# A change to a kernel

A Trainium2 kernel in raw Bass. Each change is traced through the code before it is run; then its result is given, and at the end why.

## The inputs

The reference program's inputs, by name, type and shape:

~~~text
L0_attn_x: float32 [8, 512, 128]
L0_attn_Wq: float32 [128, 1024]
L0_attn_Wk: float32 [128, 1024]
L0_attn_Wv: float32 [128, 1024]
L0_attn_pre_proj: float32 [16, 16]
L0_attn_post_proj: float32 [16, 16]
L0_attn_mem_k: float32 [16, 16, 64]
L0_attn_mem_v: float32 [16, 16, 64]
L0_attn_Wo: float32 [1024, 128]
L0_attn_bo: float32 [128]
L0_ffn_W1: float32 [8, 128, 256]
L0_ffn_b1: float32 [8, 256]
L0_ffn_W3: float32 [8, 128, 256]
L0_ffn_b3: float32 [8, 256]
L0_ffn_W2: float32 [8, 256, 128]
L0_ffn_b2: float32 [8, 128]
L0_ffn_Wg: float32 [128, 8]
L0_ffn_bg: float32 [8]
L0_ffn_Wf: float32 [128, 128]
L0_ffn_bf: float32 [128]
L1_attn_norm_w: float32 [128]
L1_attn_norm_b: float32 [128]
L1_attn_qkv_w: float32 [384, 128]
L1_attn_qkv_b: float32 [384]
L1_attn_proj_w: float32 [128, 128]
L1_attn_proj_b: float32 [128]
L1_ffn_Wr: float32 [128, 8]
L1_ffn_W1: float32 [8, 128, 512]
L1_ffn_b1: float32 [8, 512]
L1_ffn_W2: float32 [8, 512, 128]
L1_ffn_b2: float32 [8, 128]
~~~

## The kernel

This version passes the check below. Parts that the changes do not touch are left out, as marked.

~~~python
import itertools
from contextlib import ExitStack
import numpy as np
import concourse.bass as bass
from concourse import mybir
F32 = mybir.dt.float32
F32R = mybir.dt.float32r
U32 = mybir.dt.uint32
BF16 = mybir.dt.bfloat16
ALU = mybir.AluOpType
ACT = mybir.ActivationFunctionType
AX = mybir.AxisListType
P = 128
B, T, C = 8, 512, 128
NT = T // P
H, DH, NM = 16, 64, 16
HC = H * DH // P
NIT = H // 2
# ... lines 19 to 30 left out
KEYS = NM + T
UNITS = 2 * NT
BLOCKS = B * NT
TILES0 = 2 * B * NT + E0
SLOTS0 = TILES0 * P
# ... lines 36 to 41 stand in the diff
assert C == P and NS * P == ROWS_E and E1 == B and TILES0 % NT == 0
class Signal:
    def __init__(self, sem, per_row, preset=0):
        self.sem, self.per_row, self.preset = sem, per_row, preset
    def at(self, b, n):
        return b * self.per_row + (n + self.preset)
def build(nc, x, Wq, Wk, Wv, pre, post, mem_k, mem_v, Wo, bo, W1, b1, W3, b3, W2, b2, Wg, bg, Wf, bf,
          norm_w, norm_b, qkv_w, qkv_b, proj_w, proj_b, Wr, V1, c1, V2, c2, out, x0_slots, y0_slots, x_slots, y_slots):
    with ExitStack() as ctx:
        def sb(name, shape, dt=F32):
            return ctx.enter_context(nc.sbuf_tensor(name, shape, dt))
# ... lines 53 to 56 left out
        sc = ps("sc", [P, 5, 512])
        tr = ps("tr", [P, 512])
# ... lines 59 to 62 left out
        g_all = sb("g_all", [P, NIT, 2, NM])
# ... lines 64 to 77 left out
        ident_h = sb("ident_h", [P, P], BF16)
        causal = sb("causal", [P, P], BF16)
        before = sb("before", [P, P], BF16)
# ... lines 81 to 93 left out
        fb = sb("fb", [P, 7168])
        b13_b = fb[:, 0:4096].rearrange("p (e n) -> p e n", e=E0)
        w2f = fb[:, 4096:6144].rearrange("p (e m c) -> p e m c", e=E0, m=2)
        b2f_b = fb[:, 6144:7168].rearrange("p (e c) -> p e c", e=E0)
        scaled = fb[:, 0:4096].rearrange("p (c k n) -> p c k n", c=HC, k=4)
        v2 = fb[:, 0:4096].rearrange("p (e m c) -> p e m c", e=E1, m=HM1)
        xg = [fb[:, 5120 + 384 * i:5504 + 384 * i].rearrange("p (s c) -> p s c", c=C) for i in range(2)]
        c2_b = fb[:, 4096:5120].rearrange("p (e c) -> p e c", e=E1)
# ... lines 102 to 122 left out
        p0_pick = sb("p0_pick", [P, B, PICKS])
        take0 = sb("take0", [P, B, PICKS], U32)
        tile_e = sb("tile_e", [1, TILES0], mybir.dt.int32)
        x_hl = sb("x_hl", [P, 2, T], F32R)
# ... lines 127 to 140 stand in the diff
        sg = sb("sg", [P, NT, C])
        xn1T = sb("xn1T", [P, T])
        lg1 = sb("lg1", [P, NT, E1])
# ... lines 144 to 150 left out
        at = sb("at", [P, 4, PICKS])
# ... lines 152 to 161 left out
        k_flat = k_hl[:, :, :, :].rearrange("p a k n -> p (a k n)")
# ... lines 163 to 169 left out
        cmp0 = [fb[:, 4096 + 1024 * i:4096 + 1024 * (i + 1)].rearrange("p (b i j) -> p b i j", i=E0, j=E0) for i in range(2)]
        chosen0 = sb("chosen0", [P, BLOCKS, E0], BF16)
        ids0 = fb[:, 6144:6656].rearrange("p (i b) -> p i b", b=2 * BLOCKS)
        pk0 = fb[:, 6656:6912].rearrange("p (b e) -> p b e", e=E0)
        pm0 = fb[:, 6912:7168].rearrange("p (b e) -> p b e", e=E0)
# ... lines 175 to 286 left out
        mem_kept = sig("mem_kept", NIT * UNITS, 4)
        g_ready = [sig("g0_ready", NIT), sig("g1_ready", NIT)]
# ... lines 289 to 291 left out
        sc_ready = sig("sc_ready", NIT * UNITS)
        top_done = sig("top_done", NIT * UNITS)
        nmax_ready = sig("nmax_ready", NIT * UNITS)
        exp_done = sig("exp_done", NIT * UNITS)
        kept_ready = sig("kept_ready", NIT * UNITS, 4)
        rden_ready = sig("rden_ready", NIT * UNITS)
        attn_ready = sig("attn_ready", NIT * UNITS, 4)
        tr_ready = sig("tr_ready", NIT * UNITS, 4)
        attnT_ready = sig("attnT_ready", NIT * UNITS, 1)
# ... lines 301 to 364 left out
        out_ready = sig0("out_ready")
        stored = sem("stored")
        block = ctx.enter_context(nc.Block())
# ... lines 368 to 383 stand in the diff
            if name == "values1" and it < 0:
                return 0
            if name == "values1":
# ... lines 387 to 390 left out
        def misc_left(b, it, name):
            return misc_free.sem, misc_free.at(b, entry(name, it))
# ... lines 393 to 398 left out
        def c_bank(i):
            return sa[:, :] if i % 2 == 0 else bank(4)
# ... lines 401 to 412 left out
        def _(sp):
# ... lines 414 to 422 left out
            for dst, src in ((wg[:, :], Wg), (bg_b[:, :], row(bg).partition_broadcast(P))):
                sp.dma_start(dst, src).then_inc(loaded_v, 16)
            for dst, src in ((pre_col, pre), (wqT, Wq), (wkT, Wk)):
                if dst is pre_col:
                    for half in range(2):
                        sp.dma_start(pre_col[half * DH:(half + 1) * DH], heads_by_half(src, half)).then_inc(loaded_m, 16)
                else:
                    sp.dma_start(dst, src).then_inc(loaded_m, 16)
            sp.dma_start(ht[:, 0, 0:HC * NM].rearrange("p (c m) -> p c m", c=HC), mem_k).then_inc(loaded_n, 16)
            for h in range(P // NM):
                sp.dma_start(pre_row[h * NM:(h + 1) * NM], pre.rearrange("(g h) k -> h g k", g=2)[h:h + 1].to_broadcast(
                    [NM, 2, H])).then_inc(loaded_n, 16)
# ... lines 435 to 447 left out
            for dst, src in small:
                sp.dma_start(dst, src).then_inc(loaded_s, 16)
# ... lines 450 to 527 left out
        def _(pool):
# ... lines 529 to 583 left out
            for d in range(DUOS0):
# ... lines 585 to 588 left out
                pool.tensor_tensor(hu0[d % 2].rearrange("p (j n) -> p j n", j=2), hb0[d % 2][:, :, 0:HID0],
                                   hb0[d % 2][:, :, HID0:2 * HID0], ALU.mult).then_inc(hu0_ready, 1)
# ... lines 591 to 595 left out
            def split(dst, src):
                n = next(casts)
                pool.tensor_copy(dst[0], src).then_inc(cast_done, 1)
                pool.wait_ge(cast_done, n)
                return pool.tensor_tensor(dst[1], src, dst[0], ALU.subtract)
            def split_m(it, k):
                split([mt_hl[:, it, k, w, :] for w in range(2)], mt_all[:, it, k, :]).then_inc(mt_split, 1)
            def split_v1(e):
                split([v1_hl(e, w) for w in range(2)], v1[e]).then_inc(v1_split.sem, 1)
            def next_g(it, k):
                pool.tensor_copy(k_hl[:, :, k, 0:NM], g_hl[:, it % NIT, k, :, :]).then_inc(g_ready[k].sem, 1)
# ... lines 607 to 619 left out
            def picks(b):
# ... lines 621 to 632 left out
                pool.tensor_tensor(as_picks(1), pick[:, :, :, :], each(pos[:, :, :]), ALU.mult)
                pool.tensor_tensor(picked[:, 2, :, :], pick[:, :, :, :].rearrange("p k t e -> p (k t) e"),
                                   e_base[:, :].unsqueeze(1).to_broadcast([P, PICKS, E1]), ALU.mult)
# ... lines 636 to 644 left out
                pool.tensor_scalar(at[:, 1, :], of_pick[:, 1, :], float(CAP) - 0.5, THROWN, ALU.is_ge, ALU.mult)
# ... lines 646 to 649 left out
                pool.tensor_tensor(p_pick[:, bass.ds(b - 1, 1), :].rearrange("p o n -> p (o n)"), of_pick[:, 0, :], at[:, 2, :], ALU.mult)
# ... lines 651 to 666 left out
            def root1(b):
                pool.wait_ge(var1_ready.sem, var1_ready.at(b - 1, 1))
                pool.tensor_tensor(rstd1[:, bass.ds(b - 1, 1), :].rearrange("p o n -> p (o n)"),
                                   veps1[:, bass.ds(b - 1, 1), :].rearrange("p o n -> p (o n)"),
# ... lines 671 to 689 stand in the diff
                    normalise(b, v + 1, v)
                def gather0(n):
                    pool.indirect_dma_start(
                        out=y0_pick[:, n // NT, n % NT, :], out_offset=None, in_=y0_slots,
                        in_offset=bass.IndirectOffsetOnAxis(ap=put0[:, n:n + 1], axis=0)).then_inc(y0_taken.sem, 16)
                routing = picks(b) if tail else None
                for it in range(NIT):
# ... lines 697 to 704 stand in the diff
                                pool.wait_ge(v_in, 16 * (2 * E1 + 1))
                            if e >= 4:
                                n = it * UNITS if it < NIT - 1 else it * UNITS + 5
                                pool.wait_ge(sc_ready.sem, sc_ready.at(b, n))
                            split_v1(e)
                        if u == 0:
                            pool.wait_ge(sc_ready.sem, sc_ready.at(b, it * UNITS))
                            pool.nop(nofuse=True)
                            next_g(it, 1)
                        if u == 4 and not (last and it == NIT - 1):
                            pool.wait_ge(sc_ready.sem, sc_ready.at(b, it * UNITS + 4))
                            pool.nop(nofuse=True)
                            next_g(it + 1, 0)
                        if it == 0 and u == 7:
                            if tail:
# ... lines 720 to 725 left out
                        if tail and it == 1 and u == 2:
                            root(b)
                        if tail and (it, u) == (3, 1):
                            root1(b)
                        if tail and (it, u) in ((5, 5), (5, 6), (5, 7), (6, 0), (6, 1)):
                            next(routing)
                        if tail and (it, u) in SCATTER_AT:
# ... lines 733 to 740 left out
            for _ in picks(B):
# ... lines 742 to 757 left out
        def _(act):
            def copied(dst, src, stage, scale=1.0):
                act.wait_ge(su_pe, stage)
                act.activation(dst, src, ACT.Copy, scale=scale).then_inc(su_act, 1)
            def folds(first, dst):
                with act.Fori(0, 2) as i:
                    for j in range(2):
                        act.wait_ge(chunk_read.sem, (2 * HC) * i + ((first + j + 2) * HC))
                        act.activation(dst[:, bass.ds(4 * i + 2 * j, 2), :, :].rearrange("p a k c -> p (a k c)"),
                                       bank(j), ACT.Copy).then_inc(fold_copied.sem, 1)
# ... lines 768 to 774 left out
            for r in range(B):
# ... lines 776 to 780 left out
                act.activation(xn0T[r % 2], (tr, sa)[r % 2][:, :], ACT.Copy).then_inc(xn0T_ready, 1)
            for i in range(2):
                half = slice(16 * i, 16 * i + 16)
                act.wait_ge(logit0_ready, i + 1)
                act.activation(pr0[:, half, :], lg0[:, half, :], ACT.Exp).then_inc(gexp0_done, 1)
# ... lines 786 to 803 left out
            for e in range(E0):
                act.activation(w13_hl[:, e, 0, :], raw13[:, e, :], ACT.Copy).then_inc(w13_high, 1)
            def high0(q):
# ... lines 807 to 809 left out
                act.activation(x0T_hl[q % 2][0], tr[:, :], ACT.Copy).then_inc(x0T_high, 1)
# ... lines 811 to 815 left out
            def turned0(d):
# ... lines 817 to 819 left out
                act.activation(hh0T[d % 2], sa[:, :], ACT.Copy).then_inc(hh0T_ready, 1)
            def y0_out(q):
# ... lines 822 to 824 left out
                act.activation(y0_sb[q % 2], mbs[q % 2], ACT.Copy).then_inc(y0_copied, 1)
# ... lines 826 to 835 left out
            def evacuate(b, it, name, dst):
                act.wait_ge(*misc_done(b, it, name))
                return act.activation(dst, mb[:, :], ACT.Copy)
            def x_turned(b):
                act.wait_ge(xnT_ps.sem, xnT_ps.at(b, 1))
                act.activation(xnT[:, :], tr[:, :], ACT.Copy).then_inc(xnT_ready.sem, 1)
            def x_highs(b):
                act.wait_ge(xnT_ready.sem, xnT_ready.at(b, 1))
                act.wait_ge(sc_ready.sem, sc_ready.at(b, 0))
                act.activation(x_hl[:, 0, :], xnT[:, :], ACT.Copy).then_inc(x_high.sem, 1)
# ... lines 846 to 860 stand in the diff
            def row_tail(b):
                mem_turned(b - 1, 1)
                yield
                act.wait_ge(s0_ready.sem, s0_ready.at(b - 1, 1))
                act.activation(y0_pick[:, 0, :, :].rearrange("p t c -> p (t c)"), sa[:, :], ACT.Copy).then_inc(sa_read.sem, 1)
                yield
                act.wait_ge(xn1T_ps.sem, xn1T_ps.at(b - 1, 1))
                act.activation(xn1T[:, :], tr[:, :], ACT.Copy).then_inc(xn1T_ready.sem, 1)
                yield
                act.wait_ge(logit_ps.sem, logit_ps.at(b - 1, 1))
                act.activation(lg1[:, :, :], tr[:, 0:NT * E1].rearrange("p (t e) -> p t e", t=NT), ACT.Copy
# ... lines 872 to 874 left out
                act.activation(pr1[:, :, :], lg1[:, :, :], ACT.Exp).then_inc(gexp_done.sem, 1)
                yield
                act.wait_ge(pos_ps.sem, pos_ps.at(b - 1, 1))
                act.activation(pos[:, :, :].rearrange("p t e -> p (t e)"), tr[:, 0:NT * E1], ACT.Copy
# ... lines 879 to 881 left out
            def row(b, tail, last=False):
                rest = row_tail(b) if tail else None
                if tail:
                    turned(b, -2, -3)
                keys(b, 0, 0)
                if tail:
                    turned(b, -1, -2)
                for it in range(NIT):
                    for u in range(UNITS):
                        v = it * UNITS + u
                        if it == 0 and u < 3:
                            if u == 0 and tail:
                                turned(b, 0, -1)
                        else:
                            turned(b, v - 2, v - 3)
# ... lines 897 to 908 stand in the diff
                            x_turned(b + 1)
                        if tail:
                            for _ in range(ACT_TAIL.get((it, u), 0)):
# ... lines 912 to 925 left out
            def high(n):
                act.wait_ge(xg_turned.sem, n + 1)
                act.activation(xT_hl[n % 2][0], tr[:, 0:HALF], ACT.Copy).then_inc(xT_ready.sem, 1)
            def relu(n, m):
# ... lines 930 to 932 left out
                act.activation(hid[n % 2][m], bank(m)[:, 0:HALF], ACT.Relu, bias=c1c[:, n % E1, m:m + 1]
                               ).then_inc(up_act.sem, 1)
            def evacuate_c(i):
                name, r = stage(i)
                if name == "turn":
                    act.wait_ge(hT_ps.sem, r + 1)
                    act.activation(hnT[r % 2], c_bank(i), ACT.Copy).then_inc(hT_ready.sem, 1)
                if name == "v":
                    act.wait_ge(v_ps.sem, r + 1)
                    act.activation(vT[r % 2], c_bank(i), ACT.Identity, bias=v_bias[:, 0:1]).then_inc(vT_ready.sem, 1)
                if name == "cw":
                    act.wait_ge(cmax_ready.sem, r + 1)
                    act.activation(cw[:, r % 2, :], c_bank(i)[:, 0:C], ACT.Exp, bias=cmax[:, r % 2:r % 2 + 1],
                                   scale=float(1.0 / np.sqrt(T))).then_inc(cexp_done.sem, 1)
                if name == "cwT":
                    act.wait_ge(cwT_ps.sem, r + 1)
                    act.activation(cwT[:, r % 2, :], c_bank(i)[:, 0:C], ACT.Copy).then_inc(cwT_ready.sem, 1)
                if name == "apply":
                    act.wait_ge(aT_ps.sem, r + 1)
                    act.activation(aT[r % 2], c_bank(i), ACT.Copy).then_inc(aT_ready.sem, 1)
# ... lines 953 to 957 left out
            def hnorm(r):
                if r >= 2:
                    act.wait_ge(hT_ps.sem, r - 1)
                for t in range(NT):
                    ins = act.activation(hn[r % 2][:, t, :], xn_all[:, r, t * C:(t + 1) * C], ACT.Identity,
                                         bias=nbias1[:, r, t:t + 1], scale=rstd1[:, r, t:t + 1])
# ... lines 964 to 979 left out
            for n in range(UNITS_E):
# ... lines 981 to 998 left out
                if n == 1:
                    next(rest)
                    act.wait_ge(xn1_ready.sem, xn1_ready.at(B - 1, 1))
                    act.activation(xn_all[:, B - 1, :], flat(xn1), ACT.Copy).then_inc(xn1_kept.sem, 16)
# ... lines 1003 to 1011 left out
        def _(dve):
            for s in (chunk_read, fold_copied):
                dve.memset(den[:, 0:1], 0.0).then_inc(s.sem, s.preset)
# ... lines 1015 to 1038 left out
            def top2(pr, lg, rank, red_, a, b_, ties, n, exps):
# ... lines 1040 to 1050 left out
                other = pr.unsqueeze(2).to_broadcast([P, n, E0, E0])
# ... lines 1052 to 1122 left out
            def scale_chunks(first, src, col):
                with dve.Fori(0, 2) as i:
                    for j in range(2):
                        for c in range(HC):
                            dve.wait_ge(chunk_read.sem, (2 * HC) * i + ((first + j) * HC + c + 1))
                            dve.nop(nofuse=True)
                            dve.tensor_tensor(scaled[:, c, :, :], src[:, c, :].unsqueeze(1).to_broadcast([P, 4, C]),
                                              col[:, c, bass.ds(8 * i + 4 * j, 4)].unsqueeze(2).to_broadcast([P, 4, C]),
                                              ALU.mult).then_inc(chunk_ready, 1)
# ... lines 1132 to 1148 left out
            dve.tensor_scalar(qkvT[:, :, :].rearrange("p a c -> p (a c)"), qkv_raw, norm_w_col, None, ALU.mult)
            dve.drain()
            for s in (mem_kept, kept_ready, attn_ready, tr_ready, attnT_ready, av_done):
                dve.memset(den[:, 0:1], 0.0).then_inc(s.sem, s.preset)
                dve.drain()
            dve.memset(den[:, 1:2], 0.0).then_inc(su_done, 1)
            def low0(q):
                dve.wait_ge(x0T_high, q + 1)
                dve.tensor_tensor(x0T_hl[q % 2][1], tr[:, :], x0T_hl[q % 2][0], ALU.subtract).then_inc(x0T_low, 1)
            def hidden0(d):
# ... lines 1159 to 1161 left out
                for j in range(2):
                    e = dve.value_load(tile_e[0:1, 2 * d + j:2 * d + j + 1], min_val=0, max_val=E0 - 1)
                    ins = dve.tensor_tensor(hb0[d % 2][:, j, :], bank(2 * (d % 2) + j),
                                            b13_b[:, bass.ds(e, 1), :].rearrange("p o n -> p (o n)"), ALU.add)
                ins.then_inc(hb0_ready, 1)
            def silu0(d):
                dve.wait_ge(th0_ready, d + 1)
                dve.scalar_tensor_tensor(out=hh0[d % 2], in0=hh0[d % 2], scalar=1.0, in1=hu0[d % 2],
                                         op0=ALU.add, op1=ALU.mult).then_inc(hh0_ready, 1)
# ... lines 1171 to 1180 left out
            def x_lows(b):
                dve.wait_ge(x_high.sem, x_high.at(b, 1))
                dve.tensor_tensor(x_hl[:, 1, :], xnT[:, :], x_hl[:, 0, :], ALU.subtract).then_inc(x_low.sem, 1)
            def keys_low(b, it, k):
                dve.wait_ge(key_high.sem, key_high.at(b, 2 * it + k + 1))
                dve.nop(nofuse=True)
# ... lines 1187 to 1210 stand in the diff
                    dve.scalar_tensor_tensor(out=facc[:, t, :], in0=y0_pick[:, 0, t, :], scalar=p0_pick[:, bass.ds(b, 1), t],
                                             in1=bf_b[:, :], op0=ALU.mult, op1=ALU.add)
                yield
                dve.drain()
                for t in range(NT):
                    ins = dve.scalar_tensor_tensor(out=facc[:, t, :], in0=y0_pick[:, 1, t, :],
                                                   scalar=p0_pick[:, bass.ds(b, 1), NT + t],
                                                   in1=facc[:, t, :], op0=ALU.mult, op1=ALU.add)
# ... lines 1219 to 1221 left out
                dve.scalar_tensor_tensor(out=sg[:, :, :], in0=sg[:, :, :], scalar=1.0, in1=facc[:, :, :], op0=ALU.add, op1=ALU.mult)
                yield
            GATE_AT = ((5, 2), (5, 6), (6, 4))
            def row_tail(b):
# ... lines 1226 to 1228 left out
                dve.scalar_tensor_tensor(out=sg[:, :, :], in0=sg[:, :, :], scalar=0.5, in1=y0_pick[:, 0, :, :],
                                         op0=ALU.mult, op1=ALU.mult).then_inc(s0_used.sem, 1)
# ... lines 1231 to 1273 left out
                dve.reciprocal(red[:, 0:NT], red[:, 0:NT])
                yield
                dve.drain()
                dve.tensor_tensor(pr1[:, :, :], pr1[:, :, :], red[:, 0:NT].unsqueeze(2).to_broadcast([P, NT, E1]), ALU.mult)
                yield
                dve.drain()
                other = pr1[:, :, :].unsqueeze(2).to_broadcast([P, NT, E1, E1])
                own = pr1[:, :, :].unsqueeze(3).to_broadcast([P, NT, E1, E1])
                dve.tensor_tensor(cmpa[:, :, :, :], other, own, ALU.is_gt)
                dve.tensor_tensor(cmpb[:, :, :, :], other, own, ALU.is_equal)
                yield
                dve.drain()
                dve.tensor_tensor(cmpb[:, :, :, :], cmpb[:, :, :, :],
                                  ties1[:, :, :].unsqueeze(1).to_broadcast([P, NT, E1, E1]), ALU.mult)
# ... lines 1288 to 1301 left out
            def row(b, tail, last=False):
                rest = row_tail(b) if tail else None
                gating = row_gate(b)
                if tail:
                    keep(b, 0, -1)
                keys_low(b, 0, 0)
# ... lines 1308 to 1322 stand in the diff
                            for _ in range(DVE_TAIL.get((it, u), 0)):
                                next(rest)
            dve.wait_ge(x1_in, 16)
# ... lines 1326 to 1330 left out
            keep(B, 0, -1)
            def low(n):
                dve.wait_ge(xT_ready.sem, n + 1)
                dve.tensor_tensor(xT_hl[n % 2][1], tr[:, 0:HALF], xT_hl[n % 2][0], ALU.subtract).then_inc(xT_low.sem, 1)
            def relu(n, m):
# ... lines 1336 to 1338 left out
                dve.tensor_scalar(hid[n % 2][m], bank(m)[:, 0:HALF], c1c[:, n % E1, m:m + 1], 0.0, ALU.add, ALU.max
# ... lines 1340 to 1350 left out
            def weights(r):
# ... lines 1352 to 1354 left out
                dve.reciprocal(csum[:, r % 2:r % 2 + 1], csum[:, r % 2:r % 2 + 1])
                dve.drain()
                dve.tensor_scalar(cw[:, r % 2, :], cw[:, r % 2, :], csum[:, r % 2:r % 2 + 1], None, ALU.mult
# ... lines 1358 to 1377 left out
            def evacuate_c(i):
# ... lines 1379 to 1394 left out
                if name == "cw":
# ... lines 1396 to 1398 left out
                    dve.tensor_scalar(cmax[:, r % 2:r % 2 + 1], cmax[:, r % 2:r % 2 + 1], float(-1.0 / np.sqrt(T)), None,
                                      ALU.mult).then_inc(cmax_ready.sem, 1)
# ... lines 1401 to 1407 left out
            for n in range(UNITS_E):
# ... lines 1409 to 1435 left out
                if n == E1 - 1:
                    dve.wait_ge(rstd1_ready.sem, rstd1_ready.at(B, 0))
                    dve.scalar_tensor_tensor(out=nbias1[:, :, :], in0=mv1[:, :, :, 0], scalar=-1.0, in1=rstd1[:, :, :],
                                             op0=ALU.mult, op1=ALU.mult).then_inc(nbias1_ready, 1)
# ... lines 1440 to 1445 left out
        def _(pe):
# ... lines 1447 to 1461 left out
            for r in range(B + 1):
                if r < B:
# ... lines 1464 to 1466 left out
                    turn((tr, sa)[r % 2], xn_all[:, r, :]).then_inc(xn0T_ps, 1)
# ... lines 1468 to 1478 left out
            for t in range(BLOCKS):
                n = BLOCKS - t
                ins = pe.matmul(bank(2)[:, (t + 1) * E0:(BLOCKS + 1) * E0], ones_h[:, :],
                                chosen0[:, t:t + 1, :].to_broadcast([P, n, E0]), start=False, stop=(t == BLOCKS - 1),
                                skip_group_check=True)
# ... lines 1484 to 1520 left out
            pe.matmul(bank(2)[:, 2 * C:2 * C + 1], qkv_raw[:, 2 * C:3 * C], norm_b_col, start=True, stop=True).then_inc(su_pe, 1)
# ... lines 1522 to 1524 left out
            def turned0(q):
# ... lines 1526 to 1528 left out
                turn(tr, xg0[q % 2].rearrange("p s c -> p (s c)")).then_inc(xg0_turned, 1)
            tile_of = {}
            def up0(d):
# ... lines 1532 to 1535 left out
                for j in range(2):
# ... lines 1537 to 1539 left out
                    for n, (w, x_) in enumerate(PARTS):
                        ins = pe.matmul(bank(2 * (d % 2) + j), x0T_hl[q % 2][x_][:, (i % NT) * P:(i % NT + 1) * P],
# ... lines 1542 to 1564 left out
            for d in range(DUOS0 + 3):
                if d < DUOS0:
                    up0(d)
                if d % 2 == 0 and d // 2 + 1 < GROUPS0:
                    turned0(d // 2 + 1)
                if 2 <= d < DUOS0 + 2:
                    hh_turned0(d - 2)
# ... lines 1572 to 1608 stand in the diff
                ins.then_inc(av_done.sem, 1)
            def misc(b, it, name, guard, pieces):
                pe.wait_ge(*guard)
                for at, width, lhsT, rhs, start, stop in pieces:
                    ins = pe.matmul(mb[:, at:at + width], lhsT, rhs, start=start, stop=stop)
                ins.then_inc(misc_ready.sem, 1)
                return misc_left(b, it, name)
            def keys(b, it, k, guard, first):
                if first:
                    pe.wait_ge(mt_split, 2 * it + k + 1)
                return misc(b, it, f"keys{k}", guard, [(0, T, mt_hl[:, it, k, w, :], x_hl[:, m, :], i == 0, i == 2)
                                                       for i, (w, m) in enumerate(PARTS)])
            def values(b, it, k, guard):
                return misc(b, it, f"values{k}", guard, [(t * C, C, xnT[:, t * P:(t + 1) * P], n_all[:, it, k, :], True, True)
                                                         for t in range(NT)])
            def x_turned(b, guard):
                if guard is not None:
                    pe.wait_ge(*guard)
                pe.wait_ge(xn_loaded.sem, xn_loaded.at(b, 16))
                pe.nop(nofuse=True)
                turn(tr, flat(xn)).then_inc(xnT_ps.sem, 1)
                return xnT_ready.sem, xnT_ready.at(b, 1)
            def mem_turned(b, g, guard):
                pe.wait_ge(*guard)
                pe.wait_ge(mem_kept.sem, mem_kept.at(b, NIT * UNITS * (g + 1) // 2))
                for t in range(NT):
                    ins = pe.transpose(tr[:, t * P:(t + 1) * P],
# ... lines 1636 to 1638 left out
            def mem_attend(b, g):
                pe.wait_ge(memT_ready.sem, memT_ready.at(b, g + 1))
                for t in range(NT):
                    ins = pe.matmul(sa[:, t * C:(t + 1) * C], memT[:, t * P:(t + 1) * P], r_all[:, g, :],
                                    start=False, stop=(g == 1), skip_group_check=True)
                return ins
            def xn1_turned(b, guard):
                pe.wait_ge(*guard)
                pe.wait_ge(xn1_ready.sem, xn1_ready.at(b - 1, 1))
                pe.nop(nofuse=True)
                turn(tr, flat(xn1)).then_inc(xn1T_ps.sem, 1)
                return xn1T_ready.sem, xn1T_ready.at(b - 1, 1)
            def logits(b, guard):
                pe.wait_ge(*guard)
                pe.wait_ge(xn1T_ready.sem, xn1T_ready.at(b - 1, 1))
                for t in range(NT):
                    ins = pe.matmul(tr[:, t * E1:(t + 1) * E1], xn1T[:, t * P:(t + 1) * P], wr[:, :], start=True, stop=True)
                ins.then_inc(logit_ps.sem, 1)
                return lg1_read.sem, lg1_read.at(b - 1, 1)
            def positions(b, guard):
                pe.wait_ge(*guard)
                pe.wait_ge(chosen_ready.sem, chosen_ready.at(b - 1, 1))
                for t in range(NT):
                    for s in range(t + 1):
                        ins = pe.matmul(tr[:, t * E1:(t + 1) * E1], before[:, :] if s == t else ones_h[:, :],
# ... lines 1664 to 1666 left out
            def row(b, tail, last=False):
                guard = (misc_free.sem, misc_free.at(b, 0)) if tail else (xnT_ready.sem, xnT_ready.at(b, 1))
                tr_left = None
                if tail:
# ... lines 1671 to 1673 left out
                guard = keys(b, 0, 0, guard, not tail)
                if tail:
                    turned(b, -1, -2)
                    attend(b, -2, -3)
                for it in range(NIT):
# ... lines 1679 to 1688 stand in the diff
                                    turned(b, 0, -1)
                                    attend(b, -1, -2)
                                if u == 1:
# ... lines 1692 to 1694 left out
                        else:
                            turned(b, v - 2, v - 3, tr_left)
                            tr_left = None
                            if v == 4:
                                if tail:
                                    pe.wait_ge(sa_read.sem, sa_read.at(b - 1, 1))
                                    pe.nop(nofuse=True)
                                pe.matmul(sa[:, :], ones_row[:, :], bo_row[:, :, :].to_broadcast([1, NT, C]),
# ... lines 1703 to 1712 stand in the diff
                        if tail and v == 1:
                            tr_left = mem_turned(b - 1, 1, (attnT_ready.sem, attnT_ready.at(b, 0)))
                        if it == 4 and u == 2:
                            tr_left = mem_turned(b, 0, turned_by)
                        if tail and (it, u) == (2, 2):
                            tr_left = xn1_turned(b, turned_by)
                        if tail and (it, u) == (3, 2):
                            tr_left = logits(b, turned_by)
                        if tail and (it, u) == (5, 2):
# ... lines 1722 to 1735 left out
            guard = mem_turned(B - 1, 1, (attnT_ready.sem, attnT_ready.at(B, 0)))
            def turned_in(n, guard=None):
                pe.wait_ge(xg_loaded[n % 2], 32 * (n // 2 + 1))
                pe.wait_ge(*(guard or (xT_low.sem, n)))
                for s in range(3):
                    w = P if s < 2 else HALF - 2 * P
                    ins = pe.transpose(tr[:, s * P:s * P + w], xg[n % 2][0:w, s, :], ident[0:w, 0:w])
                ins.then_inc(xg_turned.sem, 1)
            def up(n, m):
# ... lines 1745 to 1748 left out
                for i, (w, x_) in enumerate(PARTS):
# ... lines 1750 to 1805 left out
            pe.wait_ge(*misc_left(B - 1, NIT - 1, "values1"))
            turned_in(0, guard)
            mem_attend(B - 1, 1).then_inc(s0_ready.sem, 1)
            for n in range(UNITS_E):
# ... lines 1810 to 1812 left out
                if n == 2:
                    guard = logits(B, guard)
# ... lines 1815 to 1820 left out
                if n == 3:
                    guard = positions(B, (xT_low.sem, n + 2))
# ... lines 1823 to 1834 left out
                if n == 1:
                    guard = xn1_turned(B, (xT_low.sem, n + 2))
# ... lines 1837 to 1875 left out
~~~

## The check

Each version is built for the chip and then run in the instruction-level simulator with its race detector on. The run must end, and the outputs must be finite and agree with the reference within bounds. A version can fail by a data race, a semaphore race, a deadlock, NaN or inf, wrong values, a read of memory that it has not written, or a refusal by the build. The simulator fills memory that was never written with NaN and refuses most reads of bytes that still belong to an earlier tile.

## Change 1, to the kernel above

~~~diff
--- before.py
+++ after.py
@@ -36,6 +36,7 @@
 GROUPS0 = TILES0 // NT
 DUOS0 = TILES0 // 2
 CUTS0 = B * T // P
+T_OF = (1, 3, 2, 0, 0, 3, 2, 1)
 KEEP_AT = (0, 144, 416, 816, 1344)
 TURN_AT = (0, 128, 384, 768, 1280)
 PARTS = ((0, 0), (0, 1), (1, 0))
@@ -127,14 +128,16 @@
         g_hl = sb("g_hl", [P, NIT, 2, 2, NM], F32R)
         k_hl = sb("k_hl", [P, 2, 2, KEYS], F32R)
         wv = sb("wv", [P, NT, 2, C])
-        top8 = sb("top8", [P, NT, 8])
-        nmax = sb("nmax", [P, NT])
-        den = sb("den", [P, NT])
-        rden = sb("rden", [P, NT])
+        top8 = sb("top8", [P, UNITS, 8])
+        nmax = sb("nmax", [P, UNITS])
+        den = sb("den", [P, UNITS])
+        rden = sb("rden", [P, UNITS])
         ex = sb("ex", [P, KEEP_AT[-1]])
         kept = sb("kept", [P, KEEP_AT[-1]])
         attn = sb("attn", [P, TURN_AT[-1]])
         attnT = sb("attnT", [P, TURN_AT[-1]])
+        ex2, kept2, attn2 = fb[:, 5888:6304], fb[:, 6304:6720], fb[:, 6720:7104]
+        attnT2 = sb("attnT2", [P, 3 * P])
         attn_mem = sb("attn_mem", [P, NT, H, NM])
         memT = sb("memT", [P, T])
         y0_pick = sb("y0_pick", [P, 2, NT, C])
@@ -368,16 +371,29 @@
         def bank(i):
             return sc[:, i, :]
         mbs = [mb[:, :], bank(4)]
-        def score_slot(u):
-            t = u % NT
+        def score_slot(b, u):
+            i = u % UNITS
+            t = T_OF[i]
             n = NM + P * (t + 1)
             if n > 512:
                 return sc[:, 0:2, :].rearrange("p a n -> p (a n)")[:, 512 - NM - 256:512 - NM - 256 + n], n
-            return bank(2 + t)[:, 0:n], n
-        def keep_slot(a, u):
-            return a[:, KEEP_AT[u % NT]:KEEP_AT[u % NT + 1]]
-        def turn_slot(a, u):
-            return a[:, TURN_AT[u % NT]:TURN_AT[u % NT + 1]]
+            turn_ = 5 * ((b * NIT * UNITS + u) // UNITS) + {0: 0, 2: 1, 3: 2, 4: 2, 6: 3, 7: 4}[i]
+            at = n if i == 4 else 0
+            return bank(2 + turn_ % 3)[:, at:at + n], n
+        def bank_of(b, u):
+            return bank(2 + (5 * ((b * NIT * UNITS + u) // UNITS) + 2) % 3)
+        def keep_slot(a, a2, u):
+            i = u % UNITS
+            t = T_OF[i]
+            if i in (4, 7):
+                return a2[:, 0:KEEP_AT[1]] if t == 0 else a2[:, KEEP_AT[1]:KEEP_AT[2]]
+            return a[:, KEEP_AT[t]:KEEP_AT[t + 1]]
+        def turn_slot(a, a2, u):
+            i = u % UNITS
+            t = T_OF[i]
+            if i in (4, 7):
+                return a2[:, 0:P] if t == 0 else a2[:, P:3 * P]
+            return a[:, TURN_AT[t]:TURN_AT[t + 1]]
         def entry(name, it):
             if name == "keys0":
                 return 4 * it + 1 if it == 0 else 4 * it
@@ -671,19 +687,20 @@
                                    neghalf[:, 0:NT], ALU.pow).then_inc(rstd1_ready.sem, 1)
             V1_AT = ((0, 6), (1, 5), (2, 1), (2, 7), (3, 6), (4, 6), (6, 7), (7, 7))
             def normalise(b, n, u):
-                t = u % NT
-                src, dst = keep_slot(kept, u), turn_slot(attn, u)
+                i = u % UNITS
+                t = T_OF[i]
+                src, dst = keep_slot(kept, kept2, u), turn_slot(attn, attn2, u)
                 it, head = divmod(u, UNITS)
                 pool.wait_ge(rden_ready.sem, rden_ready.at(b, n))
                 pool.wait_ge(tr_ready.sem, tr_ready.at(b, n - 4))
                 pool.nop(nofuse=True)
-                pool.tensor_scalar(dst, src[:, NM:NM + P * (t + 1)], rden[:, t:t + 1], 1.0, ALU.mult, ALU.mult
+                pool.tensor_scalar(dst, src[:, NM:NM + P * (t + 1)], rden[:, i:i + 1], 1.0, ALU.mult, ALU.mult
                                    ).then_inc(attn_ready.sem, 1)
                 if u == 0:
                     pool.wait_ge(memT_ps.sem, memT_ps.at(b, 0))
                     pool.nop(nofuse=True)
                 pool.tensor_scalar(attn_mem[:, t, 2 * (it % NIT) + head // NT, :], src[:, 0:NM],
-                                   rden[:, t:t + 1], 1.0, ALU.mult, ALU.mult).then_inc(mem_kept.sem, 1)
+                                   rden[:, i:i + 1], 1.0, ALU.mult, ALU.mult).then_inc(mem_kept.sem, 1)
             def row(b, tail, last=False):
                 def norm(it, u):
                     v = it * UNITS + u
@@ -697,8 +714,8 @@
                     for u in range(UNITS):
                         if it or u or tail:
                             norm(it, u - 1)
-                        if not tail and it + 1 < NIT and u in (2, 5):
-                            split_m(it + 1, int(u == 5))
+                        if not tail and it + 1 < NIT and u in (1, 4):
+                            split_m(it + 1, int(u == 4))
                         if last and (it, u) in V1_AT:
                             e = V1_AT.index((it, u))
                             if e == 0:
@@ -846,15 +863,15 @@
             def keys(b, it, k):
                 evacuate(b, it, f"keys{k}", k_hl[:, 0, k, NM:KEYS]).then_inc(key_high.sem, 1)
             def exps(b, n, u):
-                t = u % NT
-                src, w = score_slot(u)
-                act.wait_ge(nmax_ready.sem, nmax_ready.at(b, n))
-                act.activation(keep_slot(ex, u), src, ACT.Exp, bias=nmax[:, t:t + 1]).then_inc(exp_done.sem, 1)
+                i = u % UNITS
+                src, w = score_slot(b, u)
+                act.wait_ge(nmax_ready.sem, nmax_ready.at(b, n + (i == 3)))
+                act.activation(keep_slot(ex, ex2, u), src, ACT.Exp, bias=nmax[:, i:i + 1]).then_inc(exp_done.sem, 1)
             def turned(b, n, u):
-                t = u % NT
+                t = T_OF[u % UNITS]
                 act.wait_ge(tr_ready.sem, tr_ready.at(b, n))
                 act.wait_ge(av_done.sem, av_done.at(b, n - 4))
-                act.activation(turn_slot(attnT, u), tr[:, 0:P * (t + 1)], ACT.Copy).then_inc(attnT_ready.sem, 1)
+                act.activation(turn_slot(attnT, attnT2, u), tr[:, 0:P * (t + 1)], ACT.Copy).then_inc(attnT_ready.sem, 1)
             def mem_turned(b, g):
                 act.wait_ge(memT_ps.sem, memT_ps.at(b, g + 1))
                 act.activation(memT[:, :], tr[:, :], ACT.Copy).then_inc(memT_ready.sem, 1)
@@ -897,12 +914,14 @@
                         if it == NIT - 1 and u == 7 and not last:
                             x_highs(b + 1)
                         exps(b, v + 1, v)
-                        if u == 0:
-                            keys(b, it, 1)
-                        if u == 4 and it + 1 < NIT:
+                        if v == 0:
+                            keys(b, 0, 1)
+                        if u == 7 and it + 1 < NIT:
+                            keys(b, it + 1, 1)
+                        if u == 3 and it + 1 < NIT:
                             keys(b, it + 1, 0)
-                        if u == 3 or (u == 7 and it + 1 < NIT) or (u == 4 and it == NIT - 1):
-                            k = int(u != 3)
+                        if u in (1, 5):
+                            k = int(u == 5)
                             act.wait_ge(av_done.sem, av_done.at(b, it * UNITS + (k - 1) * NT))
                             evacuate(b, it, f"values{k}", wv[:, :, k, :]).then_inc(misc_free.sem, 1)
                         if it == NIT - 1 and u == 5 and not last:
@@ -1187,24 +1206,24 @@
                 dve.tensor_tensor(k_hl[:, 1, k, NM:KEYS], mb[:, :], k_hl[:, 0, k, NM:KEYS], ALU.subtract
                                   ).then_inc(misc_free.sem, 1)
             def top(b, n, u):
-                t = u % NT
-                src, w = score_slot(u)
-                dve.wait_ge(sc_ready.sem, sc_ready.at(b, n))
+                i = u % UNITS
+                src, w = score_slot(b, u)
+                dve.wait_ge(sc_ready.sem, sc_ready.at(b, n + (i == 3)))
                 dve.nop(nofuse=True)
-                dve.max(top8[:, t, :], src).then_inc(top_done.sem, 1)
+                dve.max(top8[:, i, :], src).then_inc(top_done.sem, 1)
                 dve.wait_ge(top_done.sem, top_done.at(b, n))
-                dve.tensor_scalar(nmax[:, t:t + 1], top8[:, t, 0:1], -1.0, None, ALU.mult
+                dve.tensor_scalar(nmax[:, i:i + 1], top8[:, i, 0:1], -1.0, None, ALU.mult
                                   ).then_inc(nmax_ready.sem, 1)
             def keep(b, n, u):
-                t = u % NT
-                src, w = score_slot(u)
-                dve.wait_ge(exp_done.sem, exp_done.at(b, n))
+                i = u % UNITS
+                src, w = score_slot(b, u)
+                dve.wait_ge(exp_done.sem, exp_done.at(b, n + (i == 3)))
                 dve.wait_ge(mem_kept.sem, mem_kept.at(b, n - 4))
-                dve.scalar_tensor_tensor(out=keep_slot(kept, u), in0=src, scalar=top8[:, t, 7:8],
-                                         in1=keep_slot(ex, u), op0=ALU.is_ge, op1=ALU.mult,
-                                         accum_out=den[:, t:t + 1]).then_inc(kept_ready.sem, 1)
+                dve.scalar_tensor_tensor(out=keep_slot(kept, kept2, u), in0=src, scalar=top8[:, i, 7:8],
+                                         in1=keep_slot(ex, ex2, u), op0=ALU.is_ge, op1=ALU.mult,
+                                         accum_out=den[:, i:i + 1]).then_inc(kept_ready.sem, 1)
                 dve.wait_ge(kept_ready.sem, kept_ready.at(b, n))
-                dve.reciprocal(rden[:, t:t + 1], den[:, t:t + 1]).then_inc(rden_ready.sem, 1)
+                dve.reciprocal(rden[:, i:i + 1], den[:, i:i + 1]).then_inc(rden_ready.sem, 1)
             def row_gate(b):
                 dve.wait_ge(y0_taken.sem, y0_taken.at(b, 16 * PICKS))
                 for t in range(NT):
@@ -1308,15 +1327,19 @@
                 for it in range(NIT):
                     for u in range(UNITS):
                         v = it * UNITS + u
-                        top(b, v + 1, v)
+                        for j in {3: (3, 4), 4: (5,), 5: ()}.get(u, (u,)):
+                            top(b, it * UNITS + j + 1, it * UNITS + j)
                         if it == NIT - 1 and u == 7 and not last:
                             x_lows(b + 1)
-                        if u == 1:
+                        if v == 1:
+                            keys_low(b, 0, 1)
+                        if u == 0 and it:
                             keys_low(b, it, 1)
-                        if u == 5 and it + 1 < NIT:
+                        if u == 4 and it + 1 < NIT:
                             keys_low(b, it + 1, 0)
-                        if v:
-                            keep(b, v, v - 1)
+                        for j in {4: (3, 4), 5: ()}.get(u, (u - 1,)):
+                            if it or j >= 0:
+                                keep(b, it * UNITS + j + 1, it * UNITS + j)
                         if (it, u) in GATE_AT:
                             next(gating)
                         if tail:
@@ -1572,37 +1595,52 @@
                 if d >= 3:
                     down0(d - 3)
             def scores(b, n, u):
-                t = u % NT
-                it, k = u // UNITS, u % UNITS // NT
-                dst, w = score_slot(u)
-                if u % NT == 0:
-                    pe.wait_ge(g_ready[k].sem, g_ready[k].at(b, it + 1))
-                    pe.wait_ge(*misc_left(b, it, f"keys{k}"))
+                i = u % UNITS
+                it, k = u // UNITS, i // NT
+                if i == 4:
+                    return
+                dst, w = score_slot(b, u)
+                for k_ in {0: (0,), 3: (1,)}.get(i, ()):
+                    pe.wait_ge(g_ready[k_].sem, g_ready[k_].at(b, it + 1))
+                    pe.wait_ge(*misc_left(b, it, f"keys{k_}"))
                 pe.wait_ge(kept_ready.sem, kept_ready.at(b, n - 4))
+                t = T_OF[i]
+                at = slice(t * P, (t + 1) * P)
+                if i == 3:
+                    other, _ = score_slot(b, u + 1)
+                    both = bank_of(b, u)[:, 0:2 * w].rearrange("p (k n) -> p k n", k=2)
+                    for j, (a, m) in enumerate(PARTS):
+                        pe.matmul(both, x_hl[:, a, at], k_hl[:, m, 0:2, 0:w], start=(j == 0), stop=False,
+                                  skip_group_check=True)
+                    pe.matmul(dst[:, w - P:w], ident_h[:, :], causal[:, :], start=False, stop=True,
+                              skip_group_check=True).then_inc(sc_ready.sem, 1)
+                    pe.matmul(other[:, w - P:w], ident_h[:, :], causal[:, :], start=False, stop=True,
+                              skip_group_check=True).then_inc(sc_ready.sem, 1)
+                    return
                 cut = w if w <= 512 else w - 256
                 for lo, hi in ((0, cut), (cut, w)):
                     if lo == hi:
                         continue
-                    for i, (a, m) in enumerate(PARTS):
-                        pe.matmul(dst[:, lo:hi], x_hl[:, a, t * P:(t + 1) * P], k_hl[:, m, k, lo:hi],
-                                  start=(i == 0), stop=(i == 2 and hi < w), skip_group_check=True)
+                    for j, (a, m) in enumerate(PARTS):
+                        pe.matmul(dst[:, lo:hi], x_hl[:, a, at], k_hl[:, m, k, lo:hi],
+                                  start=(j == 0), stop=(j == 2 and hi < w), skip_group_check=True)
                 pe.matmul(dst[:, w - P:w], ident_h[:, :], causal[:, :], start=False, stop=True,
                           skip_group_check=True).then_inc(sc_ready.sem, 1)
             def turned(b, n, u, tr_left=None):
-                t = u % NT
+                t = T_OF[u % UNITS]
                 pe.wait_ge(attn_ready.sem, attn_ready.at(b, n))
                 pe.wait_ge(*(tr_left or (attnT_ready.sem, attnT_ready.at(b, n - 1))))
-                src = turn_slot(attn, u)
+                src = turn_slot(attn, attn2, u)
                 for j in range(t + 1):
                     ins = pe.transpose(tr[:, j * P:(j + 1) * P], src[:, j * P:(j + 1) * P], ident[:, :])
                 ins.then_inc(tr_ready.sem, 1)
             def attend(b, n, u):
-                t = u % NT
+                t = T_OF[u % UNITS]
                 k = u % UNITS // NT
-                if t == 0:
+                if u % NT == 0:
                     pe.wait_ge(*misc_left(b, u // UNITS, f"values{k}"))
                 pe.wait_ge(attnT_ready.sem, attnT_ready.at(b, n))
-                src = turn_slot(attnT, u)
+                src = turn_slot(attnT, attnT2, u)
                 for j in range(t + 1):
                     ins = pe.matmul(sa[:, t * C:(t + 1) * C], src[:, j * P:(j + 1) * P], wv[:, j, k, :],
                                     start=False, stop=False, skip_group_check=True)
@@ -1679,10 +1717,6 @@
                     for u in range(UNITS):
                         v = it * UNITS + u
                         scores(b, v + 1, v)
-                        if u == 3:
-                            guard = values(b, it, 0, guard)
-                        if u == 7 and it + 1 < NIT:
-                            guard = values(b, it, 1, guard)
                         if it == 0 and u < 3:
                             if tail:
                                 if u == 0:
@@ -1703,10 +1737,14 @@
                                           start=True, stop=False, skip_group_check=True)
                             if v >= 4:
                                 attend(b, v - 3, v - 4)
-                        if u == 0:
-                            guard = keys(b, it, 1, guard, not tail)
-                        if u == 4:
-                            guard = keys(b, it + 1, 0, guard, not tail) if it + 1 < NIT else values(b, it, 1, guard)
+                        if v == 0:
+                            guard = keys(b, 0, 1, guard, not tail)
+                        if u == 7 and it + 1 < NIT:
+                            guard = keys(b, it + 1, 1, guard, not tail)
+                        if u == 3 and it + 1 < NIT:
+                            guard = keys(b, it + 1, 0, guard, not tail)
+                        if u in (1, 5):
+                            guard = values(b, it, int(u == 5), guard)
                         if it == 4 and u == 7:
                             mem_attend(b, 0)
                         turned_by = (attnT_ready.sem, attnT_ready.at(b, v - 2))
~~~

### Trace

1. Hunks in order.
 - `T_OF` gives the block t for each unit index i.
 - `top8`, `nmax`, `den`, `rden` widen to 8 columns. `ex2`, `kept2`, `attn2` are views of `fb`; `attnT2` is new SBUF.
 - `score_slot` rotates PSUM banks 2, 3, 4; `bank_of` and the slot helpers change with it.
 - Pool: `normalise` indexing, and `split_m` moves to u = 1, 4.
 - ACT: `exps`, `turned`, and the places of keys and values evacuations.
 - DVE: `top`, `keep`, and the order of tops, keeps and `keys_low`.
 - PE: `scores` joins units 3 and 4; `turned`, `attend`, and the places of keys and values.

2. Shapes. `T_OF = (1, 3, 2, 0, 0, 3, 2, 1)`: i = 0..3 cover t = 1,3,2,0 with k = 0; i = 4..7 cover 0,3,2,1 with k = 1. Every (t, k) occurs once, so `attn_mem[:, t, 2 * (it % NIT) + head // NT, :]` and the four `sa` column blocks are all filled. Side views: `ex2` and `kept2` are 416 wide, holding 144 (i = 4) and 272 = 16 + 256 (i = 7). `attn2` is 384 = 128 + 256, and `attnT2` matches. All fit.

3. Does the `fb` alias meet a live view? `ex2`..`attn2` lie at 5888..7104. `v2` ends at 4096, `c2_b` at 5120, and the second `xg` at 5504 + 384 = 5888, so these views of the later phase are clear of it. `w2f`, `b2f_b`, `cmp0[1]`, `ids0`, `pk0`, `pm0` overlap, but belong to the work before the rows. The first write to `ex2` is ACT's exp of unit 4 in row 0. It waits `nmax_ready` from DVE, which waits `sc_ready` from PE, and PE's unit 3 waits `g_ready[1]` from Pool. DVE, PE and Pool have therefore gone past that work. Lines 102 to 122 could hold another view of `fb`; they are left out.

4. Bank rotation. Each iteration takes five turns: units 0, 2, (3,4), 6, 7; turn s reuses the bank of s − 3. PE waits `kept_ready.at(b, n - 4)`, that is, the unit four earlier has been kept.
 - Unit 0 reuses (3,4) of the iteration before; the wait covers that iteration's unit 4.
 - Unit 2 reuses unit 6; covered exactly.
 - Unit 3 reuses unit 7; covered exactly.
 - Unit 6 reuses unit 0, with the wait at unit 2; unit 7 reuses unit 2, with the wait at unit 3.
 - Units 1 and 5 share banks 0 and 1 at distance four.
 Row boundary: 40 turns a row, 40 % 3 = 1, and b is in the turn number, so the rotation runs on. `keep(b, 0, -1)` gets (64b − 1)//8 = 8b − 1, with i = 7, which is the right bank.

5. Units 3 and 4 share one bank: can two engines collide there? The joint matmul writes 2·144 = 288 columns, below 512, with one start. Two causal matmuls follow, each raising `sc_ready`. `top(3)` waits `n + (i == 3)`, so both are done. `exps(3)` waits `nmax_ready` n + 1, after DVE's `top(4)`. `keep(3)` waits `exp_done` n + 1, after ACT's exp of unit 4. PE, DVE, ACT, DVE follow each other. The Trainium skill's PSUM page makes simultaneous reads by ScalarE and VectorE of one bank and quadrant an error; these three +1 waits exclude it.

6. Start flag. That page says first_mm clears the whole bank's bits. Only the joint matmul at j == 0 starts there, over both halves. The causal matmuls add onto bits it set, so neither half loses its sum.

7. SBUF slot reuse. `ex`, `kept`, `attn`, `attnT` slots of t = 3 and t = 2 recur at distance four, the others at eight. Waits: `keep` on `mem_kept` n − 4, `normalise` on `tr_ready` n − 4, ACT `turned` on `av_done` n − 4. For `ex`, unit 5's exp follows scores that waited for unit 1 to be kept. The small columns recur at eight. No slot is early.

8. Numbering of the `mb` users. Old order: k0(0), k1(0), v0(0), k0(1), v1(0), k1(1), v0(1). New PE order: k0(0); v = 0 k1(0); u = 1 v0(0); u = 3 k0(1); u = 5 v1(0); u = 7 k1(1); then v0(1). Last iteration: v0(7) at u = 1, v1(7) at u = 5, the same order. `entry` numbers still hold, and ACT and DVE evacuate in this order.

9. `k_hl` overwrites. k0(it+1) is written by ACT at u = 3 after `exps(3)`, hence after the joint matmul, the last reader of k = 0. k1(it+1) is written at u = 7 after `exps(7)`, hence after the last k = 1 scores. DVE's low halves wait `key_high`. `next_g(it, 1)` waits `sc_ready` 8·it; `next_g(it + 1, 0)` waits 8·it + 4, whose first increment for unit 3 comes after the joint matmul. No reader is overtaken.

10. `wv`: values0 waits `av_done` 8it − 4, so unit 3 of the previous iteration is attended; values1 waits 8it. `attend` now waits at `u % NT == 0`, units 0 and 4, the first of each k. Unit 0 is attended at u = 4 after values0 at u = 1; unit 4 at the next u = 0 after values1 at u = 5.

11. Cycles? Scores 3 need k1 low (DVE u = 0, after `top(0)`) and `g_ready[1]` (Pool u = 0, after unit 7's normalise, whose keep is at DVE u = 0). None needs scores 3. DVE at u = 4 runs `top(5)` before `keep(3)`, `keep(4)`: scores 5 need only unit 1 kept (DVE u = 2), and PE's u = 4 turn of unit 1 needs Pool u = 2. PE u = 6 turns unit 3 after DVE u = 4. While `it + 1 < NIT`, values1's guard is DVE's `keys_low` at u = 4 and k1(it+1)'s guard is ACT at u = 5. In row 0 `split_m` at Pool u = 1, 4 precedes keys at PE u = 3, 7. All advance.

12. Row end: ACT's `x_turned(b + 1)` at (7, 5) overwrites `xnT`, read by values1(7), now at PE u = 5. ACT evacuates values1 first, through `misc_done`, then copies. PE's matching transpose call is left out; ACT's order puts its `tr` use between the turns of u = 5 and u = 6, which agrees with values1 at u = 5. `V1_AT` waits stand for earlier PE work; keys and values0 moved earlier, so those counts cover no less of them.

13. The bank number depends on b, and `bass.ds(b - 1, 1)` suggests b is a loop value. Then `bank(2 + turn_ % 3)` indexes `sc[:, i, :]` by an expression with // and %, where other code uses `bass.ds`. The row loops are left out, and the Trainium skill does not say. This remains the open risk. Growth is about 1.7 KiB per partition; the total cannot be formed.

14. Forecast: no ordering or value fault was found. The riskiest access is the shared bank of units 3 and 4, closed by `nmax_ready.at(b, n + (i == 3))` and its two companions. A refusal by the build over the bank index is the main residual. A pass is expected.

Verdict before the run: it passes the check (chance of passing: 66 in 100).

### Result

The version passed the check. It also gave the right result on a Trainium2 chip.

## Why change 1 passed

A near version failed with a data race:

~~~text
PsumBankConflict: PSUM bank conflict (core 0): DVE READ(sc) and the earlier PE WRITE(sc) both use PSUM bank 4, partitions 0-31, and nothing orders them: the earlier instruction is PE instruction #823 and engine DVE is only synchronized with PE instructions through #822.
Prior Instruction I-22228 :  PE Matmult out=[dt.float32@sc_set+2208:[[2560, 128], [1, 128]]] in=[dt.bfloat16@causal_set:[[128, 128], [1, 128]], dt.bfloat16@ident_h_set:[[128, 128], [1, 128]]] start_tensor_calc=False stop_tensor_calc=True tile_size=(128, 128) tile_position=(0, 0)  update:S[sc_ready]++1
[cut]
~~~

From that version to this one:

~~~diff
--- before.py
+++ after.py
@@ -866,5 +866,5 @@
                 i = u % UNITS
                 src, w = score_slot(b, u)
-                act.wait_ge(nmax_ready.sem, nmax_ready.at(b, n))
+                act.wait_ge(nmax_ready.sem, nmax_ready.at(b, n + (i == 3)))
                 act.activation(keep_slot(ex, ex2, u), src, ACT.Exp, bias=nmax[:, i:i + 1]).then_inc(exp_done.sem, 1)
             def turned(b, n, u):
@@ -1209,5 +1209,5 @@
                 i = u % UNITS
                 src, w = score_slot(b, u)
-                dve.wait_ge(sc_ready.sem, sc_ready.at(b, n))
+                dve.wait_ge(sc_ready.sem, sc_ready.at(b, n + (i == 3)))
                 dve.nop(nofuse=True)
                 dve.max(top8[:, i, :], src).then_inc(top_done.sem, 1)
@@ -1218,5 +1218,5 @@
                 i = u % UNITS
                 src, w = score_slot(b, u)
-                dve.wait_ge(exp_done.sem, exp_done.at(b, n))
+                dve.wait_ge(exp_done.sem, exp_done.at(b, n + (i == 3)))
                 dve.wait_ge(mem_kept.sem, mem_kept.at(b, n - 4))
                 dve.scalar_tensor_tensor(out=keep_slot(kept, kept2, u), in0=src, scalar=top8[:, i, 7:8],
@@ -1328,5 +1328,6 @@
                     for u in range(UNITS):
                         v = it * UNITS + u
-                        top(b, v + 1, v)
+                        for j in {3: (3, 4), 4: (5,), 5: ()}.get(u, (u,)):
+                            top(b, it * UNITS + j + 1, it * UNITS + j)
                         if it == NIT - 1 and u == 7 and not last:
                             x_lows(b + 1)
@@ -1337,6 +1338,7 @@
                         if u == 4 and it + 1 < NIT:
                             keys_low(b, it + 1, 0)
-                        if v:
-                            keep(b, v, v - 1)
+                        for j in {4: (3, 4), 5: ()}.get(u, (u - 1,)):
+                            if it or j >= 0:
+                                keep(b, it * UNITS + j + 1, it * UNITS + j)
                         if (it, u) in GATE_AT:
                             next(gating)
~~~

The tightest place is the PSUM bank that units 3 and 4 now share. PE raises `sc_ready` twice there, after each of two causal matmuls. In the near version `top` for unit 3 waited `sc_ready.at(b, n)`, only the first raise, so DVE could read while PE wrote the second half.

The message fits. Its PE write starts at 2208 = 4·512 + 160, and 160 = 144 + (144 − 128) is `other[:, w - P:w]`, unit 4's causal matmul. Bank 4 is `2 + turn_ % 3` for turn 2, and DVE was synchronised only one PE instruction short. The message does not name the DVE read, but before `top` for unit 4 waits for the second raise, the only DVE read of that bank in the printed code is unit 3's `dve.max`.

The columns are disjoint, but the rule is per bank: the message reports the conflict so, and the Trainium skill's PSUM page makes a TensorE write with a VectorE access to one bank and quadrant an error even at disjoint columns.

`sc_ready.at(b, n + (i == 3))` closes this pair. `nmax_ready.at(b, n + (i == 3))` keeps unit 3's exp behind unit 4's top, and `exp_done.at(b, n + (i == 3))` keeps unit 3's keep behind unit 4's exp. Omitting only one of these was not run.

The trace in hindsight. The forecast was right. Step 5 decided it, naming all three +1 waits.

Step 11 is false for the first iteration: "DVE u = 0, after `top(0)`". There the code says `if v == 1:` with `keys_low(b, 0, 1)`, after unit 1's top; u = 0 holds only where `it` is nonzero. Neither top needs the joint matmul, so no cycle follows.

Step 13's doubt about a bank index holding b, and the uncounted space total, are settled by the pass. Step 3 rested partly on left-out lines 102 to 122, and step 12 on the left-out transpose call.

To carry over. When two units' PSUM results are packed into one bank and quadrant with separate completion increments, check that every read of the first unit by another engine is ordered with the second unit's writes (here it waits for the last write to the bank), and that the reads of the two units by different engines are ordered, because a collision is judged by bank and quadrant and not by column.
